# A change to a kernel

A Trainium2 kernel in raw Bass. Each change is traced through the code before it is run; then its result is given, and at the end why.

## The inputs

From the reference program:

~~~python
kernel_name = 'mk_macaron_d2_jaxref_r8_4b9b11'
~~~

The reference program's inputs, by name, type and shape:

~~~text
L0_attn_x: float32 [8, 512, 128]
L0_attn_ln1_g: float32 [128]
L0_attn_ln1_b: float32 [128]
L0_attn_ln2_g: float32 [128]
L0_attn_ln2_b: float32 [128]
L0_attn_Wq: float32 [128, 128]
L0_attn_bq: float32 [128]
L0_attn_Wk: float32 [128, 128]
L0_attn_bk: float32 [128]
L0_attn_Wv: float32 [128, 128]
L0_attn_bv: float32 [128]
L0_attn_Wi: float32 [128, 1]
L0_attn_bi: float32 [1]
L0_attn_Wf: float32 [128, 1]
L0_attn_bf: float32 [1]
L0_attn_Wo: float32 [128, 128]
L0_attn_bo: float32 [128]
L0_attn_W1: float32 [128, 384]
L0_attn_b1: float32 [384]
L0_attn_W2: float32 [384, 128]
L0_attn_b2: float32 [128]
L0_ffn_norm_w: float32 [128]
L0_ffn_w1: float32 [512, 128]
L0_ffn_w3: float32 [512, 128]
L0_ffn_w2: float32 [128, 512]
L0_ffn_gate_w: float32 [8, 128]
L0_ffn_a1: float32 [8, 16, 128]
L0_ffn_b1: float32 [8, 512, 16]
L0_ffn_a3: float32 [8, 16, 128]
L0_ffn_b3: float32 [8, 512, 16]
L0_ffn_a2: float32 [8, 16, 512]
L0_ffn_b2: float32 [8, 128, 16]
L1_attn_Wk: float32 [128, 128]
L1_attn_Wq: float32 [128, 128]
L1_attn_Wv: float32 [128, 128]
L1_attn_Wa: float32 [128, 128]
L1_attn_Wb: float32 [128, 128]
L1_ffn_centroids: float32 [8, 128]
L1_ffn_ln_g: float32 [8, 128]
L1_ffn_ln_b: float32 [8, 128]
L1_ffn_w1: float32 [8, 128, 512]
L1_ffn_b1: float32 [8, 512]
L1_ffn_w2: float32 [8, 512, 128]
L1_ffn_b2: float32 [8, 128]
~~~

## The kernel

This version passes the check below. Parts that the changes do not touch are left out, as marked.

~~~python
from contextlib import ExitStack
import numpy as np
import concourse.bass as bass
from concourse import mybir
F32 = mybir.dt.float32
F32R = mybir.dt.float32r
BF16 = mybir.dt.bfloat16
I32 = mybir.dt.int32
ALU = mybir.AluOpType
ACT = mybir.ActivationFunctionType
AX = mybir.AxisListType.X
P = 128
T = 4
S = P * T
NCH = 8
E = 8
R = 16
J = 4
# ... lines 19 to 22 left out
NT = NCH * S // P + E
# ... lines 24 to 26 left out
STAGES = [("l0f", 0), ("l0a", 0), ("l0f", 1), ("l1f", 0), ("l1a", 0), ("l1f", 1)]
class Sem:
    def __init__(self, sem, per_chunk=1):
        self.sem, self.k = sem, per_chunk
    def __call__(self, g, n=None, ago=0):
        v = g * self.k + ((self.k if n is None else n) - ago * self.k)
        return self.sem, (max(v, 0) if isinstance(v, int) else v)
class Item:
    def __init__(self, c, p, q, count, unit, call, stage):
        self.c, self.p, self.g, self.h = c, p, c + count * call, q + count // unit * call
        self.gs, self.stage = c + count * stage, stage
def step(s, count, unit, lanes, call, stage, body, i=None):
    def item(s):
        if i is None:
            return Item(s, s % unit, s // unit, count, unit, call, stage) if 0 <= s < count else None
        return Item(unit * i + s, s % unit, i + s // unit, count, unit, call, stage)
    body(*[item(s - n) for n in range(lanes)])
def pipeline(eng, count, unit, lanes, call, stage, body, first=0, skip=0, early=()):
    args = (count, unit, lanes, call, stage, body)
    first = max(lanes, unit, first)
    rounds = (count - first) // unit
    for s in range(skip, first):
        step(s, *args)
    if rounds > 0:
        with eng.Fori(0, rounds) as i:
            for s in range(first, first + unit):
                step(s, *args, i)
    for s in range(first + unit * rounds, count + lanes - 1):
        for at, run in early:
            if at == s:
                run()
        step(s, *args)
def build(nc, d, out):
    with ExitStack() as ctx:
        def sb(name, shape, dt=F32):
            return ctx.enter_context(nc.sbuf_tensor(name, shape, dt))
        def sem(name, per_chunk=1):
            return Sem(ctx.enter_context(nc.semaphore(name)), per_chunk)
        def tok(ap):
            return ap.rearrange("p (t d) -> p t d", t=T)
        bank = [ctx.enter_context(nc.psum_tensor(f"bank{i}", [P, S], F32)) for i in range(8)]
        x = sb("x", [P, NCH * T, P])
        ident = sb("ident", [P, P]); ident_bf = sb("ident_bf", [P, P], BF16)
        neghalf = sb("neghalf", [P, T])
        pri = sb("pri", [P, T, E])
        w2 = sb("w2", [P, J, P])
        gate = sb("gate", [P, E]); normw = sb("normw", [P, 1])
        a1 = sb("a1", [P, P]); a3 = sb("a3", [P, P]); a2 = sb("a2", [P, J, P])
# ... lines 75 to 97 left out
        sil = [sb(f"sil{i}", [P, S]) for i in range(2)]
        act_ = [[sb(f"act{s}{i}", [P, S]) for i in range(2)] for s in range(2)]
# ... lines 100 to 103 left out
        hT, gi, gf, go = tT, sil[0], sil[1], act_[0][0]
        iv, num, den, oaT = act_[0][1], act_[1][0], act_[1][1], gab[0][1]
# ... lines 106 to 111 left out
        region = sb("region", [P, E]); one8 = sb("one8", [P, E]); tile_i = sb("tile_i", [P, NT], I32)
        tile_no = sb("tile_no", [P, NT])
# ... lines 114 to 119 left out
        cnt = sb("cnt", [P, E]); cnt_i = sb("cnt_i", [P, E], I32); nt_i = sb("nt_i", [P, E], I32); ntf = sb("ntf", [P, E])
        ends = sb("ends", [P, E]); jump = sb("jump", [P, E]); past = sb("past", [P, NT, E]); hop = sb("hop", [P, NT, E])
        tab = sb("tab", [P, 2, NT]); tab_e = sb("tab_e", [P, NT], I32); tab_row = sb("tab_row", [P, NT], I32)
        pad_i = sb("pad_i", [P, E], I32)
        rf = [sb(f"rf{i}", [P, 2, T]) for i in range(2)]
# ... lines 125 to 131 stand in the diff
        rows_in = nc.dram_tensor("rows_in", [NROWS, W], F32, kind="Internal").ap()
        rows_out = nc.dram_tensor("rows_out", [NCH * S + 2 * E * P, P], F32, kind="Internal").ap()
        yT, zT, pr_, pT = tT, mT[0], [act_[0][0], act_[0][1]], [act_[1][0], act_[1][1]]
        vu = [z, h2]
        mxr = sb("mxr", [P, 2]); nmx = sb("nmx", [P, 2]); rs = sb("rs", [P, 2]); rsi = sb("rsi", [P, T])
        tick = sb("tick", [P, 1]); held = sb("held", [P, 3])
        with nc.sbuf_tensor("split", [P, 29 * S], F32R) as split:
            def parts(n, width=S):
                return tuple(split[:, (n + k) * S:(n + k) * S + width] for k in range(2))
            w1s, w3s, b1s, b3s = parts(0), parts(2), parts(4), parts(6)
            a1s, a3s = (tuple(split[:, 8 * S + (k + i) * P:8 * S + (k + i + 1) * P] for k in range(2)) for i in (0, 2))
# ... lines 143 to 149 stand in the diff
        loads = whole(
            ("wif", wif), ("wv", wv), ("wo", wo), ("wm1", wm1),
            ("bm1", bm1), ("wm2", wm2), ("wk_l1", wk_l1), ("wq_l1", wq_l1), ("wv_l1", wv_l1), ("waT", waT), ("wbT", wbT),
# ... lines 153 to 160 stand in the diff
        routing_constants = sem("routing_constants", 6 + E)
        prod_ready, prod_saved, scaled, spread, weight_high, weight_low = (
            sem("prod_ready"), sem("prod_saved"), sem("scaled"), sem("spread"), sem("weight_high"), sem("weight_low"))
        x_done, bn_done, stats_ready = sem("x_done"), sem("bn_done", 4), sem("stats_ready")
        scale_steps, normed, transposed = sem("scale_steps", 2), sem("normed"), sem("transposed")
# ... lines 166 to 189 left out
        arrived = sem("arrived")
        carried_s, carried_o, ids_ready = sem("carried_s"), sem("carried_o"), sem("ids_ready")
        routing_reset, inv_steps = sem("routing_reset"), sem("inv_steps", 2)
        numbered, factors = sem("numbered"), sem("factors")
# ... lines 194 to 201 stand in the diff
        sc_ready, max_done, nmax_done, exp_done, pT_ready, pT_saved = (
            sem(n, 4) for n in ("sc_ready", "max_done", "nmax_done", "exp_done", "pT_ready", "pT_saved"))
        rsum_done, ao_ready, ao_done = sem("rsum_done", 4), sem("ao_ready", 4), sem("ao_done", 4)
        block = ctx.enter_context(nc.Block())
        STEPS = [(0, 0), (1, 0), (0, 1), (1, 1), (2, 0), (3, 0), (2, 1), (3, 1)]
        LAST = [STEPS.index((j, 1)) + 1 for j in range(J)]
# ... lines 208 to 211 left out
        def expert_of(eng, tile):
            return eng.value_load(tab_e[0:1, bass.ds(tile.c, 1)], min_val=0, max_val=E - 1)
        LANES = {"l0f": 4, "l0a": 6, "l1f": 3, "l1a": 3}
        UNIT = {"l0f": 2, "l0a": 2, "l1f": 4, "l1a": 2}
        def steps_early(stage):
            if stage in (-1, len(STAGES) - 1) or STAGES[stage][0] == "l1f" or STAGES[stage + 1][0] == "l1a":
                return 0
            return 2 if STAGES[stage][0] == "l0f" and STAGES[stage + 1][0] == "l0a" else 1
        def run_stage(eng, stage, bodies):
            def args(n):
                kind, call = STAGES[n]
                return NCH, UNIT[kind], LANES[kind], call, n, bodies[kind]
            n = steps_early(stage)
            end = NCH + LANES[STAGES[stage][0]] - 1
            early = [(end - n + k, lambda k=k: step(k, *args(stage + 1))) for k in range(n)]
            first = NCH if STAGES[stage][0] == "l1f" else 0
            pipeline(eng, *args(stage), first=first, skip=steps_early(stage - 1), early=early)
# ... lines 229 to 241 stand in the diff
            else:
                eng.wait_ge(*x_done(NCH * stage, ago=1))
        def first_chunk(ch):
            return ch.stage == 0 and isinstance(ch.c, int) and ch.c == 0
        def xc(ch):
            return x[:, bass.ds(ch.c * T, T), :]
        def fl(ap):
            return ap.rearrange("p t d -> p (t d)")
        kept_pe, kept_act, kept_dve = [], [], []
        @block.sync
        def _(sp):
            o = out.rearrange("a s d -> (a s) d").rearrange("(n p) d -> p n d", p=P)
            xd = d["x"].rearrange("(n p) d -> p n d", p=P)
            sp.dma_start(x[:, 0:T, :], xd[:, 0:T, :]).then_inc(x0_loaded.sem, 16)
            for dst, src in ffn_loads:
                sp.dma_start(dst, src).then_inc(ffn_loaded.sem, 16)
            sp.dma_start(x[:, T:, :], xd[:, T:, :]).then_inc(x_loaded.sem, 16)
            for dst, src in loads:
                sp.dma_start(dst, src).then_inc(weights_loaded.sem, 16)
            sp.wait_ge(*routing_constants(0))
            sp.dma_start(rows_in[EXTRA:, :].rearrange("(n p) d -> p n d", p=P), zrow[:, E:, :]).then_inc(extra_zeroed.sem, 16)
            sp.wait_ge(*x_done(NCH * max(n for n, (kind, _) in enumerate(STAGES) if kind == "l0f") + NCH - 1))
            for dst, src in late_loads:
                sp.dma_start(dst, src).then_inc(late_loaded.sem, 16)
            for call in range(CALLS):
                sp.wait_ge(*ends_ready(call))
                for e, r in enumerate(window(sp, pad_i, 0, E, EXTRA - P)):
                    sp.dma_start(rows_in[bass.ds(r, P), :], zrow[:, e, :]).then_inc(padded.sem, 16)
                sp.wait_ge(*tabs_ready(call))
                sp.wait_ge(*padded(call))
                for i in range(4):
# ... lines 273 to 294 stand in the diff
                    sp.dma_start(got[p], rows_out[bass.ds(c * S, S), :].rearrange("(t p) d -> p t d", p=P)
                                 ).then_inc(fetched[p].sem, 16)
                def store(c):
                    sp.dma_start(o[:, bass.ds(c * T, T), :], x[:, bass.ds(c * T, T), :]).then_inc(x_stored.sem, 16)
                final = call == CALLS - 1 and STAGES[-1][0] == "l1f"
                for p in range(2):
                    fetch(p, p)
                with sp.Fori(0, NCH // 2 - 1) as i:
                    for p in range(2):
                        sp.wait_ge(*arrived(2 * i + (p + NCH * call)))
# ... lines 305 to 307 left out
                if final:
                    for c in range(NCH - 2, NCH):
                        sp.wait_ge(*arrived(c + NCH * call))
                        store(c)
            if STAGES[-1][0] != "l1f":
                for c in range(NCH):
                    sp.wait_ge(*x_done(c + NCH * (len(STAGES) - 1)))
                    store(c)
            sp.wait_ge(x_stored.sem, 16 * NCH)
        @block.tensor
        def _(pe):
            mm, tr = nc.tensor.matmul, nc.tensor.transpose
            def transpose4(dst, src):
                for t in range(T):
                    last = tr(bank[dst][:, t * P:(t + 1) * P], src(t), ident[:, :])
                return last
            pe.wait_ge(*constants(0))
            def mm3(dst, w, m, start, stop, **more):
                mm(dst, w[0], m[0], start=start, stop=False, **more)
                mm(dst, w[0], m[1], start=False, stop=False, **more)
                return mm(dst, w[1], m[0], start=False, stop=stop, **more)
            def products():
# ... lines 330 to 338 stand in the diff
                        return
                    (j, s), g, p = STEPS[k - 1], main.g, main.p
                    f = slice(j * P, (j + 1) * P)
                    if k == 1:
# ... lines 343 to 357 left out
                def down(j):
# ... lines 359 to 365 left out
                    for s in range(2):
                        mm(bank[BV[s]][:, :], a2[:, j, :], act_[s][j % 2][:, :], start=j == 0, stop=j == J - 1)
                    pe.wait_ge(*summed(g, j + 1))
                    mm(bank[BOUT][:, :], w2[:, j, :], gsum[j % 2][:, :], start=j == 0, stop=False
                       ).then_inc(hidden_used.sem, 1)
                def mask(n, src):
# ... lines 372 to 375 left out
                    for t in range(T):
                        if n < 2:
                            last = mm(bank[BMISC][:, t * P:(t + 1) * P], src(t), ident_bf[:, :], start=True, stop=True)
                        else:
                            last = tr(bank[BMISC][:, t * P:(t + 1) * P], src(t), ident[:, :])
# ... lines 381 to 395 left out
                if tail is not None:
                    pe.wait_ge(*r_ready(tail.g))
                    mm(bank[BOUT][:, :], b2[:, :], rr[:, :], start=False, stop=True).then_inc(out_ready.sem, 1)
# ... lines 399 to 406 left out
                if pre is not None:
# ... lines 408 to 410 left out
                    for t in range(T):
                        last = mm(bank[BMISC][:, t * E:(t + 1) * E], tT[pre.p][:, t * P:(t + 1) * P], gate[:, :],
# ... lines 413 to 427 left out
                mask(2, lambda t: wts[:, t:t + 1].to_broadcast([P, P]))
# ... lines 429 to 434 left out
            def l0_attn(st, pre, gat, nrm, up, dn):
                if nrm is not None:
# ... lines 437 to 440 left out
                    for t in range(T):
                        last = mm(bank[6][:, t:t + 1], den[0:1, t * P:(t + 1) * P], ones[0:1, 0:1], start=True, stop=True)
                    last.then_inc(oab_ready.sem, 1)
                if gat is not None:
# ... lines 445 to 447 left out
                    for b, w in ((1, wi_b), (2, wf_b), (3, wo), (0, wv)):
                        mm(bank[b][:, :], w[:, :], hT[gat.p][:, :], start=True, stop=True).then_inc(gates_ready.sem, 1)
# ... lines 450 to 452 left out
                if dn is not None:
                    pe.wait_ge(*m_squared(dn.g))
                    pe.wait_ge(*x_done(dn.gs, ago=1))
                    for j in range(JM):
                        last = mm(bank[4][:, :], wm2[:, j, :], msq[j][:, :], start=j == 0, stop=j == JM - 1)
# ... lines 458 to 465 left out
                if up is not None:
# ... lines 467 to 470 left out
                    for j in range(JM):
                        if j == 2:
                            pe.wait_ge(*m_saved(g, 1))
                        mm(bank[5 + j % 2][:, :], wm1[:, j * P:(j + 1) * P], h2T[:, :], start=True, stop=True
# ... lines 475 to 478 left out
            def route(st, pre, srt):
                if srt is not None:
# ... lines 481 to 483 left out
                    for t in range(T):
                        last = mm(bank[7][:, t * E:(t + 1) * E], xnT[p][:, t * P:(t + 1) * P], cen[:, :],
# ... lines 486 to 491 left out
                if srt is not None:
                    pe.wait_ge(*top1_done(g))
                    pe.wait_ge(*rank_read(g, ago=1))
                    for t in range(T + 1):
                        for u in range(min(t + 1, T)):
# ... lines 497 to 525 stand in the diff
                    last.then_inc(o_ready.sem, 1)
            def l1_attn(st, pre, main):
                def rows(n):
                    if main is None:
                        return
                    g, p = main.g, main.p
                    if n < T:
                        pe.wait_ge(*exp_done(g, n - 1))
                        mm(bank[n % 2][:, :], zT[p][:, n * P:(n + 1) * P], yT[p][:, :], start=True, stop=True
# ... lines 535 to 540 left out
                    if n >= 2:
# ... lines 542 to 544 left out
                        for t in range(T):
                            last = mm(bank[4 + k][:, 0:P], pT[k][:, t * P:(t + 1) * P], vu[p][:, t, :],
# ... lines 547 to 556 left out
                if pre is not None:
                    pe.wait_ge(*yT_saved(pre.g))
                    mm(bank[7][:, :], gmat[:, :], yT[pre.p][:, :], start=True, stop=True).then_inc(zT_ready.sem, 1)
                rows(4)
                if pre is not None:
                    pe.wait_ge(*zT_saved(pre.g))
                    for t in range(T):
                        last = mm(bank[7][:, t * P:(t + 1) * P], yT[pre.p][:, t * P:(t + 1) * P], wuT[:, :],
# ... lines 565 to 567 left out
            for stage, (kind, call) in enumerate(STAGES):
                before_stage(pe, stage)
                if kind == "l0a":
                    pe.wait_ge(spread.sem, 2)
                run_stage(pe, stage, {"l0f": l0_ffn, "l0a": l0_attn, "l1f": route, "l1a": l1_attn})
                if kind == "l1f":
                    if call == 0:
# ... lines 575 to 581 stand in the diff
            act.wait_ge(ffn_loaded.sem, 16 * len(ffn_loads))
            def products():
                act.wait_ge(weights_loaded.sem, 16 * len(loads))
                act.wait_ge(prod_ready.sem, 2)
# ... lines 586 to 591 stand in the diff
                    if main is None:
                        return
                    g = main.g
                    act.wait_ge(*h1_ready(g, k))
                    act.wait_ge(*act_done(g, k - 2))
                    af(sil[(k - 1) % 2][:, :], bank[BH1[STEPS[k - 1][0] % 2]][:, :], ACT.Silu).then_inc(silu_done.sem, 1)
                def mask(n, dst, **affine):
# ... lines 599 to 604 left out
                    af(dst[:, :], bank[BMISC][:, :], ACT.Copy, **affine).then_inc(maskT_saved.sem, 1)
                silu(1)
                silu(2)
                if tail is not None:
                    act.wait_ge(*out_ready(tail.g))
                    act.wait_ge(*back_ready(tail.g, ago=1))
                    af(oT[:, :], bank[BOUT][:, :], ACT.Copy).then_inc(outT_saved.sem, 1)
                if pre is not None:
                    act.wait_ge(*transposed(pre.gs))
                    act.wait_ge(*hidden_used(pre.g, ago=2))
                    af(tT[pre.p][:, :], bank[BMISC][:, :], ACT.Copy, scale=normw[:, 0:1])
                    af(ts[pre.p][0], bank[BMISC][:, :], ACT.Copy, scale=normw[:, 0:1]).then_inc(t_ready.sem, 1)
                    if first_chunk(pre):
                        for dst, w, f in SPLITS:
                            af(dst[0], w[:, :], ACT.Copy, scale=f).then_inc(weight_high.sem, 1)
                        af(b2[:, :], b2[:, :], ACT.Copy, scale=LORA).then_inc(scaled.sem, 1)
                silu(3)
                silu(4)
                if pre is not None:
                    act.wait_ge(*delta(pre.g))
                    act.wait_ge(*maskT_ready(pre.g, ago=1))
                    af(th[:, :], dlt[:, :], ACT.Tanh, scale=0.5).then_inc(tanh_done.sem, 1)
                    act.wait_ge(*tanh_done(pre.g))
                    af(wts[:, :], th[:, :], ACT.Copy, scale=-0.5, bias=0.5).then_inc(slot_w.sem, 1)
# ... lines 629 to 633 left out
                mask(3, wT[pre.p][1] if pre is not None else None, scale=-1.0, bias=1.0)
                silu(7)
                silu(8)
                if pre is not None:
                    g, p = pre.g, pre.p
                    act.wait_ge(*h3_ready(g, ago=2))
                    for i in range(2):
                        for k, (dst, src) in enumerate(((uas[p][i][0], ua[i]), (uds[p][i][0], ud[i]))):
                            act.wait_ge(*u_masked(g, 2 * i + k + 1))
                            af(dst, src[:, :], ACT.Copy).then_inc(u_high.sem, 1)
            def l0_attn(st, pre, gat, nrm, up, dn):
                if gat is not None:
                    g = gat.g
                    act.wait_ge(*oa_ready(g, ago=1))
                    for n, (b, dst, bias) in enumerate(((1, gi, bif[:, 0:1]), (2, gf, bif[:, 1:2]), (3, go, vecs[:, 5:6]))):
                        act.wait_ge(*gates_ready(g, n + 1))
                        af(dst[:, :], bank[b][:, :], ACT.Sigmoid, bias=bias).then_inc(gates_saved.sem, 1)
                if up is not None:
                    act.wait_ge(*h2T_ready(up.g))
                    af(h2T[:, :], bank[7][:, :], ACT.Identity, bias=vecs[:, 3:4], scale=vecs[:, 2:3]).then_inc(h2T_saved.sem, 1)
                if dn is not None:
                    act.wait_ge(*mo_ready(dn.g))
                    act.wait_ge(*mback_ready(dn.g, ago=1))
                    af(moT[:, :], bank[4][:, :], ACT.Identity, bias=vecs[:, 6:7]).then_inc(moT_saved.sem, 1)
                if pre is not None and isinstance(pre.c, int) and pre.c == 0:
                    act.wait_ge(weights_loaded.sem, 16 * len(loads))
                    for n, w in enumerate((wi_b, wf_b)):
                        af(w[:, :], wif[:, n:n + 1].to_broadcast([P, P]), ACT.Copy).then_inc(spread.sem, 1)
                if pre is not None:
                    act.wait_ge(*transposed(pre.gs))
                    act.wait_ge(*gates_ready(pre.g, ago=2))
                    af(hT[pre.p][:, :], bank[7][:, :], ACT.Identity, bias=vecs[:, 1:2], scale=vecs[:, 0:1]
                       ).then_inc(hT_saved.sem, 1)
                if up is not None:
                    g = up.g
                    act.wait_ge(*m_leaky(g, ago=1))
                    for j in range(JM):
                        act.wait_ge(*m_ready(g, j + 1))
                        af(mpre[j][:, :], bank[5 + j % 2][:, :], ACT.Identity, bias=bm1[:, j:j + 1]).then_inc(m_saved.sem, 1)
                if up is not None:
                    act.wait_ge(*mo_ready(g, ago=1))
                    for j in range(JM):
                        act.wait_ge(*m_leaky(g, j + 1))
                        af(msq[j][:, :], mlk[j][:, :], ACT.Square).then_inc(m_squared.sem, 1)
            def route(st, pre, srt):
                if pre is not None:
                    act.wait_ge(*transposed(pre.gs))
                    act.wait_ge(*aff_ready(pre.g, ago=2))
                    af(xnT[pre.p % 2][:, :], bank[6][:, :], ACT.Copy).then_inc(xnT_saved.sem, 1)
                if srt is not None:
                    act.wait_ge(*alpha_arg(srt.g))
                    act.wait_ge(*alpha_ready(srt.g, ago=1))
                    af(alt[:, :], ala[:, :], ACT.Tanh, scale=0.5).then_inc(alpha_tanh.sem, 1)
                if pre is not None:
                    act.wait_ge(*factors(pre.g))
                    for t in range(T):
# ... lines 690 to 708 stand in the diff
                        return
                    g = main.g
                    if n < T:
                        k = n % 2
# ... lines 713 to 715 left out
                        af(pr_[k][:, :], bank[k][:, :], ACT.Exp, bias=nmx[:, k:k + 1], accum_out=rs[:, k:k + 1]
                           ).then_inc(exp_done.sem, 1)
                    if 1 <= n <= T:
# ... lines 719 to 721 left out
                        af(pT[k][:, :], bank[2 + k][:, :], ACT.Copy).then_inc(pT_saved.sem, 1)
                rows(0)
                if pre is not None:
                    act.wait_ge(*transposed(pre.gs))
                    act.wait_ge(*ao_ready(pre.g, ago=2))
                    af(yT[pre.p][:, :], bank[7][:, :], ACT.Copy).then_inc(yT_saved.sem, 1)
# ... lines 728 to 730 left out
                if pre is not None:
                    act.wait_ge(*zT_ready(pre.g))
                    af(zT[pre.p][:, :], bank[7][:, :], ACT.Copy).then_inc(zT_saved.sem, 1)
                rows(4)
                if pre is not None:
                    act.wait_ge(*v_ready(pre.g))
                    af(fl(vu[pre.p]), bank[7][:, :], ACT.Copy).then_inc(v_saved.sem, 1)
            for stage, (kind, call) in enumerate(STAGES):
                before_stage(act, stage)
                run_stage(act, stage, {"l0f": l0_ffn, "l0a": l0_attn, "l1f": route, "l1a": l1_attn})
                if kind == "l1f":
# ... lines 742 to 748 stand in the diff
            bc = lambda ap: ap.unsqueeze(2).to_broadcast([P, T, E])
            def aggregate(g, halves, tmp, meanvar, done, ready, squares):
                even, odd = (lambda n: halves[:, :, n]), (lambda n: halves[:, :, 3 + n])
                dve.wait_ge(*done(g, 1))
                v.tensor_tensor(tmp[:, 0, :], even(1), odd(1), ALU.add)
                v.tensor_tensor(tmp[:, 1, :], even(1), odd(1), ALU.subtract)
                v.tensor_tensor(tmp[:, 2, :], even(2), odd(2), ALU.add).then_inc(done.sem, 1)
# ... lines 756 to 759 left out
                v.scalar_tensor_tensor(meanvar[:, :, 1], tmp[:, 2, :], 1.0 / P, tmp[:, 3, :], ALU.mult, ALU.add
                                       ).then_inc(done.sem, 1)
                dve.wait_ge(*done(g, 4))
                for dst, f, c in squares:
                    last = v.tensor_scalar(dst, meanvar[:, :, 1], f, c, ALU.mult, ALU.add)
                last.then_inc(ready.sem, 1)
            def statistics(st, eps2, rows=(1, 3)):
                if st is None:
                    return
                if st.stage:
                    dve.wait_ge(*x_done(st.gs, ago=NCH))
                elif isinstance(st.c, int) and st.c == 1:
# ... lines 772 to 796 left out
            def l0_ffn(st, pre, main, tail):
                def hidden(k):
# ... lines 799 to 804 left out
                    a = act_[s][j % 2]
                    v.tensor_tensor(a[:, :], bank[BH3[j % 2]][:, :], sil[(k - 1) % 2][:, :], ALU.mult).then_inc(act_done.sem, 1)
# ... lines 807 to 811 left out
                def top2(s):
# ... lines 813 to 823 left out
                    else:
                        dve.wait_ge(*onehots(g, 1))
                        link(v.scalar_tensor_tensor(lg2[:, :, :], oh[0][:, :, :, 0], -3e38, lg[:, :, :], ALU.mult, ALU.add), 5)
# ... lines 827 to 830 left out
                    for t in range(T):
                        last = v.tensor_tensor(oh[s][:, t, :, :], pr[:, t, :].unsqueeze(2).to_broadcast([P, E, R]),
                                               mx[:, 2 * s + 1, t:t + 1].unsqueeze(2).to_broadcast([P, E, R]), ALU.is_equal)
# ... lines 834 to 849 left out
                if tail is not None:
                    dve.wait_ge(*back_ready(tail.g))
                    v.scalar_tensor_tensor(xc(tail), tok(bank[BOUT][:, :]), 0.5, xc(tail), ALU.mult, ALU.add
# ... lines 853 to 869 left out
                if main is not None:
# ... lines 871 to 877 left out
                    v.tensor_tensor(rr[:, :], r1[:, :], r2[:, :], ALU.add).then_inc(r_ready.sem, 1)
            def l0_attn(st, pre, gat, nrm, up, dn):
# ... lines 880 to 886 left out
                if nrm is not None:
# ... lines 888 to 890 left out
                    v.tensor_scalar(denc[:, 0, :], bank[6][:, 0:T], EPS_DEN, None, ALU.add).then_inc(den_steps.sem, 1)
# ... lines 892 to 894 left out
                    for t in range(T):
                        last = v.scalar_tensor_tensor(z[:, t, :], bank[5][:, t * P:(t + 1) * P], denc[:, 1, t:t + 1],
                                                      ys[nrm.p][:, t, :], ALU.mult, ALU.add)
# ... lines 898 to 906 left out
                if gat is not None:
# ... lines 908 to 912 left out
                    v.scalar_tensor_tensor(iv[:, :], bank[0][:, :], vecs[:, 4:5], gi[:, :], ALU.add, ALU.mult
                                           ).then_inc(scan_steps.sem, 1)
                    v.tensor_tensor_scan(den[:, :], gf[:, :], gi[:, :], 0.0, ALU.mult, ALU.add).then_inc(scan_steps.sem, 1)
                    dve.wait_ge(*scan_steps(g, 1))
                    v.tensor_tensor_scan(num[:, :], gf[:, :], iv[:, :], 0.0, ALU.mult, ALU.add).then_inc(scan_steps.sem, 1)
# ... lines 918 to 924 left out
                if dn is not None:
                    dve.wait_ge(*mback_ready(dn.g))
                    dve.wait_ge(*z_added(dn.g))
                    v.tensor_tensor(xc(dn), tok(bank[4][:, :]), xc(dn), ALU.add).then_inc(x_done.sem, 1)
                statistics(st, EPS_LN)
            def route(st, pre, srt):
                normalise(pre, 3, False, scattered[pre.p](pre.h, ago=1) if pre is not None else None)
                if pre is not None:
                    p = pre.p % 2
                    dve.wait_ge(*x_done(pre.gs, ago=2))
                    v.tensor_scalar(rf[p][:, 0, :], sc[p][:, 1, :], 0.5, 1.0, ALU.mult, ALU.add)
                    v.scalar_tensor_tensor(rf[p][:, 1, :], mv[p][:, :, 0], -0.5, sc[p][:, 1, :], ALU.mult, ALU.mult
                                           ).then_inc(factors.sem, 1)
                    v.tensor_copy(yw[pre.p][:, :, P:W], token[:, bass.ds(pre.c * T, T)].unsqueeze(2)).then_inc(numbered.sem, 1)
# ... lines 939 to 956 left out
                if srt is not None:
                    dve.wait_ge(*rank_ready(g))
                    dve.wait_ge(*top1_done(g))
                    v.tensor_tensor(pos[:, :, :], bank[5][:, 0:T * E].rearrange("p (t e) -> p t e", t=T),
                                    nxt[:, :].unsqueeze(1).to_broadcast([P, T, E]), ALU.add).then_inc(row_steps.sem, 1)
                    dve.wait_ge(*row_steps(g, 1))
                    v.tensor_tensor(nxt[:, :], bank[5][:, T * E:T * E + E], nxt[:, :], ALU.add).then_inc(rank_read.sem, 1)
                    v.tensor_tensor(pos[:, :, :], pos[:, :, :], oh1[p][:, :, :], ALU.mult).then_inc(row_steps.sem, 1)
                    dve.wait_ge(*row_steps(g, 2))
                    v.tensor_reduce(slot[:, :], pos[:, :, :], AX, ALU.add).then_inc(row_steps.sem, 1)
# ... lines 967 to 970 left out
                    v.tensor_scalar(alpha[:, bass.ds(srt.c * T, T)], alt[:, :], 0.25, 0.25, ALU.mult, ALU.add
                                    ).then_inc(alpha_ready.sem, 1)
            def tables(call):
                def link(ins, n):
                    ins.then_inc(tab_steps.sem, 1)
                    dve.wait_ge(*tab_steps(call, n))
                dve.wait_ge(*alpha_ready(NCH * call + NCH - 1))
                v.tensor_copy(pad_i[:, :], nxt[:, :]).then_inc(ends_ready.sem, 1)
                link(v.tensor_tensor(cnt[:, :], nxt[:, :], region[:, :], ALU.subtract), 1)
                link(v.tensor_scalar(cnt_i[:, :], cnt[:, :], float(P - 1), None, ALU.add), 2)
                link(v.tensor_scalar(nt_i[:, :], cnt_i[:, :], P.bit_length() - 1, None, ALU.arith_shift_right), 3)
                link(v.tensor_copy(ntf[:, :], nt_i[:, :]), 4)
                v.tensor_scalar(jump[:, :], ntf[:, :], float(-P), float(REGION), ALU.mult, ALU.add)
                link(v.tensor_tensor_scan(ends[:, :], one8[:, :], ntf[:, :], 0.0, ALU.mult, ALU.add), 5)
                over_e = lambda ap, n=NT: ap.unsqueeze(1).to_broadcast([P, n, E])
                link(v.tensor_tensor(past[:, :, :], tile_no[:, :].unsqueeze(2).to_broadcast([P, NT, E]), over_e(ends[:, :]),
                                     ALU.is_ge), 6)
                v.tensor_reduce(tab[:, 0, :], past[:, :, :], AX, ALU.add)
                link(v.tensor_tensor(hop[:, :, :], past[:, :, :], over_e(jump[:, :]), ALU.mult), 7)
                link(v.tensor_reduce(tab[:, 1, :], hop[:, :, :], AX, ALU.add), 8)
# ... lines 991 to 1012 stand in the diff
                    return
                dve.wait_ge(*fetched[ch.p](ch.h))
                for t in range(T):
                    xt = xc(ch)[:, t, :]
                    last = v.scalar_tensor_tensor(xt, got[ch.p][:, t, :], alpha[:, bass.ds(ch.c * T + t, 1)], xt,
                                                  ALU.mult, ALU.add)
                last.then_inc(arrived.sem, 1)
                dve.wait_ge(*arrived(ch.g))
            def l1_attn(st, pre, main):
                def rows(n):
# ... lines 1023 to 1036 left out
                    if n >= 2:
# ... lines 1038 to 1040 left out
                        v.scalar_tensor_tensor(xi, bank[4 + n % 2][:, 0:P], rsi[:, n - 2:n - 1], xi, ALU.mult, ALU.add
# ... lines 1042 to 1056 left out
            for stage, (kind, call) in enumerate(STAGES):
                if kind == "l1f":
                    dve.wait_ge(*routing_constants(0))
                    v.tensor_copy(nxt[:, :], region[:, :]).then_inc(routing_reset.sem, 1)
                    dve.wait_ge(*routing_reset(call))
                run_stage(dve, stage, {"l0f": l0_ffn, "l0a": l0_attn, "l1f": route, "l1a": l1_attn})
# ... lines 1063 to 1070 stand in the diff
        def _(pool):
            pool.memset(ident[:, :], 0.0).then_inc(zeroed.sem, 1)
            pool.wait_ge(zeroed.sem, 1)
            pool.affine_select(out=ident[:, :], in_=ident[:, :], compare_op=ALU.not_equal, fill=1.0, base=0,
                               pattern=[[-1, P]], channel_multiplier=1).then_inc(constants.sem, 1)
            pool.memset(neghalf[:, :], -0.5).then_inc(constants.sem, 1)
            pool.wait_ge(constants.sem, 1)
            pool.tensor_copy(ident_bf[:, :], ident[:, :]).then_inc(constants.sem, 1)
# ... lines 1079 to 1090 left out
            def l0_ffn(st, pre, main, tail):
                def total(j):
# ... lines 1093 to 1097 left out
                    pool.tensor_tensor(out=gsum[j % 2][:, :], in0=gab[0][j % 2][:, :], in1=gab[1][j % 2][:, :], op=ALU.add
# ... lines 1099 to 1129 left out
            def l0_attn(st, pre, gat, nrm, up, dn):
                if nrm is not None:
                    g = nrm.g
                    pool.wait_ge(*z_ready(g))
                    pool.tensor_tensor(out=xc(nrm), in0=xc(nrm), in1=z[:, :, :], op=ALU.add).then_inc(z_added.sem, 1)
# ... lines 1135 to 1144 left out
            def carry_wait(ready, g, done, n):
                pool.wait_ge(*done(g, ago=1))
                pool.wait_ge(*ready(g))
                pool.tensor_tensor(out=held[:, n:n + 1], in0=one8[:, 0:1], in1=one8[:, 0:1], op=ALU.mult).then_inc(done.sem, 1)
            def route(st, pre, srt):
                scales(st)
                if srt is not None:
                    carry_wait(rows_ready, srt.g, carried_s, 1)
# ... lines 1153 to 1163 stand in the diff
                for e in range(E):
                    pool.memset(region[:, e:e + 1], float(e * REGION)).then_inc(routing_constants.sem, 1)
                pool.memset(one8[:, :], 1.0).then_inc(routing_constants.sem, 1)
                pool.memset(zrow[:, :, 0:P], 0.0).then_inc(routing_constants.sem, 1)
                pool.memset(lower[:, :], 1.0).then_inc(zeroed.sem, 1)
# ... lines 1169 to 1171 left out
                pool.iota(tile_i[:, :], pattern=[[1, NT]], base=0, channel_multiplier=0).then_inc(zeroed.sem, 1)
# ... lines 1173 to 1177 left out
                pool.tensor_copy(zrow[:, :, P:W], token_i[:, NCH * T:].unsqueeze(2)).then_inc(routing_constants.sem, 1)
                pool.wait_ge(*routing_constants(0))
            for stage, (kind, call) in enumerate(STAGES):
                run_stage(pool, stage, {"l0f": l0_ffn, "l0a": l0_attn, "l1f": route, "l1a": l1_attn})
# ... lines 1182 to 1188 stand in the diff
    i = {n: np.asarray(a) for n, a in inputs.items()}
    f, a, m, t = "L0_ffn_", "L0_attn_", "L1_ffn_", "L1_attn_"
    D = P
    lay = {
        "x": i["L0_attn_x"].reshape(-1, D),
        "w1": i[f + "w1"].T, "w3": i[f + "w3"].T,
        "w2": i[f + "w2"].T.reshape(J, P, D).transpose(1, 0, 2),
        "gate": i[f + "gate_w"].T, "normw": i[f + "norm_w"].reshape(D, 1),
        "a1": i[f + "a1"].reshape(E * R, D).T, "a3": i[f + "a3"].reshape(E * R, D).T,
        "a2": i[f + "a2"].reshape(E * R, J, P).transpose(2, 1, 0),
        "b1": i[f + "b1"].transpose(0, 2, 1).reshape(E * R, J * P),
        "b3": i[f + "b3"].transpose(0, 2, 1).reshape(E * R, J * P),
# ... lines 1201 to 1208 left out
        "e1": i[m + "w1"].transpose(1, 0, 2), "eb1": i[m + "b1"].reshape(1, -1),
        "e2": i[m + "w2"].reshape(E, J, P, D).transpose(2, 0, 1, 3), "eb2": i[m + "b2"].reshape(1, -1),
# ... lines 1211 to 1218 left out
~~~

## The check

Each version is built for the chip and then run in the instruction-level simulator with its race detector on. The run must end, and the outputs must be finite and agree with the reference within bounds. A version can fail by a data race, a semaphore race, a deadlock, NaN or inf, wrong values, a read of memory that it has not written, or a refusal by the build. The simulator fills memory that was never written with NaN and refuses most reads of bytes that still belong to an earlier tile.

## Change 1, to the kernel above

~~~diff
--- before.py
+++ after.py
@@ -125,7 +125,7 @@
         eb2b = sb("eb2b", [P, E, P])
         xin = [sb(f"xin{i}", [P, W]) for i in range(4)]
         xlT = [sb(f"xlT{i}", [P, P]) for i in range(2)]
-        hb, hbT = sil, [act_[0][0], act_[0][1]]
+        hbT = [act_[0][0], act_[0][1]]
         ob = [sb(f"ob{i}", [P, P]) for i in range(4)]
         ids = [sb(f"ids{i}", [P, 1], I32) for i in range(4)]
         got = [yn4[2], yn4[3]]
@@ -143,7 +143,8 @@
             ts = [parts(9), parts(11)]
             uas = [[parts(13 + 8 * p + 2 * i) for i in range(2)] for p in range(2)]
             uds = [[parts(17 + 8 * p + 2 * i) for i in range(2)] for p in range(2)]
-        e1 = sb("e1", [P, E, J * P]); e2 = sb("e2", [P, E, J, P]); eb1b = sb("eb1b", [P, E, J * P])
+        e1 = [sb(f"e1{i}", [P, J * P]) for i in range(4)]; e2 = sb("e2", [P, E, J, P])
+        eb1r = sb("eb1r", [E * J, P]); eb1T = sb("eb1T", [P, E, J])
         whole = lambda *pairs: [(t[tuple([slice(None)] * len(d[n].shape))], d[n]) for n, t in pairs]
         ffn_loads = whole(("normw", normw), ("gate", gate), ("a1", a1), ("a3", a3), ("b1", b1), ("w1", w1), ("b3", b3),
                           ("w3", w3), ("a2", a2), ("w2", w2), ("b2", b2))
@@ -153,8 +154,7 @@
             ("cen", cen), ("lng", lng), ("lnb", lnb))
         loads += [(vecs[:, 0:7], d["vecs"]), (bif[:, :], d["bif"].to_broadcast([P, 2])),
                   (eb2b[:, :, :].rearrange("p e d -> p (e d)"), d["eb2"].to_broadcast([P, E * P]))]
-        late_loads = whole(("e1", e1), ("e2", e2)) + [
-            (eb1b[:, :, :].rearrange("p e f -> p (e f)"), d["eb1"].to_broadcast([P, E * J * P]))]
+        late_loads = [(e2[:, :, :, :], d["e2"]), (eb1r[:, :], d["eb1"].rearrange("o (n p) -> (o n) p", p=P))]
         ffn_loaded, weights_loaded, late_loaded = sem("ffn_loaded"), sem("weights_loaded"), sem("late_loaded")
         x0_loaded, x_loaded, x_stored = sem("x0_loaded"), sem("x_loaded"), sem("x_stored")
         zeroed, constants = sem("zeroed"), sem("constants", 4 + E)
@@ -194,8 +194,9 @@
         ends_ready, tab_steps, tabs_ready = sem("ends_ready"), sem("tab_steps", 8), sem("tabs_ready")
         extra_zeroed, padded = sem("extra_zeroed", 16), sem("padded", 16 * E)
         tile_in = [sem(f"tile_in{i}", 16) for i in range(4)]
-        tile_T, xlT_saved, hid_ready, hb_ready, hbT_ready, hbT_saved, o_ready, ob_ready = (
-            sem(n) for n in ("tile_T", "xlT_saved", "hid_ready", "hb_ready", "hbT_ready", "hbT_saved", "o_ready", "ob_ready"))
+        wts_in = [sem(f"wts_in{i}", 16) for i in range(4)]
+        tile_T, xlT_saved, hid_ready, relu_act, relu_dve, o_ready, ob_ready = (
+            sem("tile_T"), sem("xlT_saved"), sem("hid_ready", 2), sem("relu_act"), sem("relu_dve"), sem("o_ready"), sem("ob_ready"))
         tile_out = [sem(f"tile_out{i}", 16) for i in range(4)]
         yT_saved, zT_ready, zT_saved, v_ready, v_saved = (
             sem("yT_saved"), sem("zT_ready"), sem("zT_saved"), sem("v_ready"), sem("v_saved"))
@@ -229,13 +230,13 @@
         def window(eng, row, first, n, most):
             return nc.values_load_multi_w_load_instructions(row[0:1, bass.ds(first, n)], engines=(eng.engine,),
                                                             min_val=0, max_val=most)[1]
-        def experts(eng, kept, n0, n3, *tiles):
-            if n0 is None or isinstance(n0.c, int):
-                return [expert_of(eng, t) if t is not None else None for t in tiles]
-            at = n0.p
+        def experts(eng, kept, lanes, *wanted):
+            if lanes[-1] is None or isinstance(lanes[-1].c, int):
+                return [expert_of(eng, t) if t is not None else None for t in wanted]
+            at, n = lanes[0].p, len(lanes) - 1
             if at == 0:
-                kept[:] = window(eng, tab_e, n3.c, 6 if n0 not in tiles else 7, E - 1)
-            return [kept[at + {n3: 0, n0: 3}.get(t, 2)] for t in tiles]
+                kept[:] = window(eng, tab_e, lanes[-1].c, 4 + n, E - 1)
+            return [kept[at + n - lanes.index(t)] for t in wanted]
         def before_stage(eng, stage):
             if stage in AFTER:
                 eng.wait_ge(*ob_ready(NT * (STAGES[stage - 1][1] + 1), ago=1))
@@ -273,22 +274,27 @@
                     sp.wait_ge(*scattered[i](NCH // 4 * (call + 1), ago=1))
                 if call == 0:
                     sp.wait_ge(*extra_zeroed(0))
-                def load(t, b, r=None):
+                def load(t, b, r=None, e=None):
                     if r is None:
                         r = sp.value_load(tab_row[0:1, bass.ds(t, 1)], min_val=0, max_val=NROWS - P)
+                        e = expert_of(sp, Item(t, b, t, NT, 4, call, 0))
                     sp.dma_start(xin[b][:, :], rows_in[bass.ds(r, P), :]).then_inc(tile_in[b].sem, 16)
+                    sp.dma_start(e1[b][:, :], d["e1"][:, bass.ds(e, 1), :].rearrange("p a f -> p (a f)")
+                                 ).then_inc(wts_in[b].sem, 16)
                 for b in range(4):
                     load(b, b)
-                def next_load(t, b, r=None):
+                def next_load(t, b, r=None, e=None):
                     sp.wait_ge(*tile_T(t + NT * call))
                     sp.wait_ge(*ids_ready(t + NT * call))
-                    load(t + 4, b, r)
+                    sp.wait_ge(*hid_ready(t + NT * call))
+                    load(t + 4, b, r, e)
                 for b in range(4):
                     next_load(b, b)
                 with sp.Fori(0, NT // 4 - 2) as i:
                     starts = window(sp, tab_row, 4 * i + 8, 4, NROWS - P)
+                    owners = window(sp, tab_e, 4 * i + 8, 4, E - 1)
                     for b in range(4):
-                        next_load(4 * i + (4 + b), b, starts[b])
+                        next_load(4 * i + (4 + b), b, starts[b], owners[b])
                 for b in range(4):
                     sp.wait_ge(*tile_out[b](NT // 4 * (call + 1), ago=1))
                 def fetch(c, p):
@@ -330,9 +336,11 @@
                 pe.wait_ge(weights_loaded.sem, 16 * len(loads))
                 mm(bank[0][:, 0:P], waT[:, :], wk_l1[:, :], start=True, stop=True).then_inc(prod_ready.sem, 1)
                 mm(bank[1][:, 0:P], wv_l1[:, :], wbT[:, :], start=True, stop=True).then_inc(prod_ready.sem, 1)
+                pe.wait_ge(late_loaded.sem, 16 * len(late_loads))
+                tr(bank[3][:, 0:E * J], eb1r[:, :], ident[0:E * J, 0:E * J]).then_inc(prod_ready.sem, 1)
                 pe.wait_ge(prod_saved.sem, 1)
                 mm(bank[2][:, 0:P], wq_l1[:, :], wak[:, :], start=True, stop=True).then_inc(prod_ready.sem, 1)
-                pe.wait_ge(prod_saved.sem, 3)
+                pe.wait_ge(prod_saved.sem, 4)
             def l0_ffn(st, pre, main, tail):
                 def hidden(k):
                     if main is None:
@@ -497,29 +505,29 @@
                             last = mm(bank[5][:, t * E:(t + 1) * E], (lower if u == t else ones)[:, :], oh1[p][:, u, :],
                                       start=u == 0, stop=u == min(t, T - 1))
                     last.then_inc(rank_ready.sem, 1)
-            def expert(n0, n1, n2, n3):
-                e_n1, e_n3 = experts(pe, kept_pe, n0, n3, n1, n3)
+            def expert(n0, n1, n2):
+                e_n2, = experts(pe, kept_pe, (n0, n1, n2), n2)
                 if n1 is not None:
-                    p, e = n1.p % 2, e_n1
+                    p = n1.p % 2
                     pe.wait_ge(*xlT_saved(n1.g))
-                    pe.wait_ge(*hb_ready(n1.g, ago=2))
-                    mm(bank[p][:, :], xlT[p][:, :], e1[:, bass.ds(e, 1), :].rearrange("p a f -> p (a f)"),
-                       start=True, stop=True).then_inc(hid_ready.sem, 1)
+                    pe.wait_ge(*wts_in[n1.p](n1.h))
+                    for j in range(J):
+                        if j == 0:
+                            pe.wait_ge(*relu_act(n1.g, ago=2))
+                        if j == 2:
+                            pe.wait_ge(*relu_dve(n1.g, ago=2))
+                        last = mm(bank[2 * p + j // 2][:, (j % 2) * P:(j % 2 + 1) * P], e1[n1.p][:, j * P:(j + 1) * P], xlT[p][:, :], start=True, stop=True)
+                        if j % 2:
+                            last.then_inc(hid_ready.sem, 1)
                 if n0 is not None:
                     pe.wait_ge(*tile_in[n0.p](n0.h))
                     pe.wait_ge(*xlT_saved(n0.g, ago=2))
                     tr(bank[4 + n0.p % 2][:, 0:P], xin[n0.p][:, 0:P], ident[:, :]).then_inc(tile_T.sem, 1)
                 if n2 is not None:
-                    p = n2.p % 2
-                    pe.wait_ge(*hb_ready(n2.g))
-                    pe.wait_ge(*hbT_saved(n2.g, ago=2))
-                    for j in range(J):
-                        last = tr(bank[2 + p][:, j * P:(j + 1) * P], hb[p][:, j * P:(j + 1) * P], ident[:, :])
-                    last.then_inc(hbT_ready.sem, 1)
-                if n3 is not None:
-                    p, e = n3.p % 2, e_n3
-                    pe.wait_ge(*hbT_saved(n3.g))
-                    pe.wait_ge(*ob_ready(n3.g, ago=2))
+                    p, e = n2.p % 2, e_n2
+                    pe.wait_ge(*relu_act(n2.g))
+                    pe.wait_ge(*relu_dve(n2.g))
+                    pe.wait_ge(*ob_ready(n2.g, ago=2))
                     for j in range(J):
                         last = mm(bank[6 + p][:, 0:P], hbT[p][:, j * P:(j + 1) * P],
                                   e2[:, bass.ds(e, 1), j, :].rearrange("p a d -> p (a d)"), start=j == 0, stop=j == J - 1)
@@ -575,7 +583,7 @@
                         products()
                     pe.wait_ge(*tabs_ready(call))
                     pe.wait_ge(late_loaded.sem, 16 * len(late_loads))
-                    pipeline(pe, NT, 4, 4, call, stage, expert, first=8)
+                    pipeline(pe, NT, 4, 3, call, stage, expert, first=8)
         @block.scalar
         def _(act):
             af = nc.scalar.activation
@@ -586,6 +594,8 @@
                 af(wak[:, :], bank[0][:, 0:P], ACT.Copy).then_inc(prod_saved.sem, 1)
                 af(wuT[:, :], bank[1][:, 0:P], ACT.Copy).then_inc(prod_saved.sem, 1)
                 act.wait_ge(prod_ready.sem, 3)
+                af(eb1T[:, :, :].rearrange("p e j -> p (e j)"), bank[3][:, 0:E * J], ACT.Copy).then_inc(prod_saved.sem, 1)
+                act.wait_ge(prod_ready.sem, 4)
                 af(gmat[:, :], bank[2][:, 0:P], ACT.Copy).then_inc(prod_saved.sem, 1)
             def l0_ffn(st, pre, main, tail):
                 def silu(k):
@@ -690,19 +700,22 @@
                         xt, f = xc(pre)[:, t, :], rf[pre.p % 2]
                         last = af(xt, xt, ACT.Identity, bias=f[:, 1, t:t + 1], scale=f[:, 0, t:t + 1])
                     last.then_inc(x_done.sem, 1)
-            def expert(n0, n1, n2, n3):
-                e_n0, = experts(act, kept_act, n0, n3, n0)
+            def expert(n0, n1, n2):
+                e_n0, e_n1 = experts(act, kept_act, (n0, n1, n2), n0, n1)
                 if n0 is not None:
                     p, e = n0.p % 2, e_n0
                     act.wait_ge(*tile_T(n0.g))
                     act.wait_ge(*hid_ready(n0.g, ago=2))
                     af(xlT[p][:, :], bank[4 + p][:, 0:P], ACT.Identity, bias=lnb[:, bass.ds(e, 1)], scale=lng[:, bass.ds(e, 1)]
                        ).then_inc(xlT_saved.sem, 1)
-                if n2 is not None:
-                    p = n2.p % 2
-                    act.wait_ge(*hbT_ready(n2.g))
-                    act.wait_ge(*o_ready(n2.g, ago=2))
-                    af(hbT[p][:, :], bank[2 + p][:, :], ACT.Relu).then_inc(hbT_saved.sem, 1)
+                if n1 is not None:
+                    p, e = n1.p % 2, e_n1
+                    act.wait_ge(*hid_ready(n1.g, 1))
+                    act.wait_ge(*o_ready(n1.g, ago=2))
+                    for j in range(2):
+                        last = af(hbT[p][:, j * P:(j + 1) * P], bank[2 * p][:, j * P:(j + 1) * P], ACT.Relu,
+                                  bias=eb1T[:, bass.ds(e, 1), j])
+                    last.then_inc(relu_act.sem, 1)
             def l1_attn(st, pre, main):
                 def rows(n):
                     if main is None:
@@ -742,7 +755,8 @@
                     if call == 0:
                         products()
                     act.wait_ge(*tabs_ready(call))
-                    pipeline(act, NT, 4, 4, call, stage, expert, first=8)
+                    act.wait_ge(prod_saved.sem, 4)
+                    pipeline(act, NT, 4, 3, call, stage, expert, first=8)
         @block.vector
         def _(dve):
             v = nc.vector
@@ -991,22 +1005,24 @@
                 v.tensor_scalar(tab_e[:, :], tab[:, 0, :], float(E - 1), None, ALU.min)
                 v.scalar_tensor_tensor(tab_row[:, :], tile_no[:, :], float(P), tab[:, 1, :], ALU.mult, ALU.add
                                        ).then_inc(tabs_ready.sem, 1)
-            def expert(n0, n1, n2, n3):
-                e_n1, e_n3 = experts(dve, kept_dve, n0, n3, n1, n3)
+            def expert(n0, n1, n2):
+                e_n1, e_n2 = experts(dve, kept_dve, (n0, n1, n2), n1, n2)
                 if n1 is not None:
                     dve.wait_ge(*tile_in[n1.p](n1.h))
                     dve.wait_ge(*tile_out[n1.p](n1.h, ago=1))
                     v.tensor_copy(ids[n1.p][:, :], xin[n1.p][:, P:W]).then_inc(ids_ready.sem, 1)
                     p, e = n1.p % 2, e_n1
                     dve.wait_ge(*hid_ready(n1.g))
-                    dve.wait_ge(*hbT_ready(n1.g, ago=2))
-                    v.tensor_tensor(hb[p][:, :], bank[p][:, :], eb1b[:, bass.ds(e, 1), :].rearrange("p a f -> p (a f)"), ALU.add
-                                    ).then_inc(hb_ready.sem, 1)
-                if n3 is not None:
-                    p, e = n3.p % 2, e_n3
-                    dve.wait_ge(*o_ready(n3.g))
-                    dve.wait_ge(*tile_out[n3.p](n3.h, ago=1))
-                    v.tensor_tensor(ob[n3.p][:, :], bank[6 + p][:, 0:P], eb2b[:, bass.ds(e, 1), :].rearrange("p a d -> p (a d)"), ALU.add
+                    dve.wait_ge(*o_ready(n1.g, ago=2))
+                    for j in range(2, J):
+                        last = v.tensor_scalar(hbT[p][:, j * P:(j + 1) * P], bank[2 * p + 1][:, (j - 2) * P:(j - 1) * P],
+                                               eb1T[:, bass.ds(e, 1), j], 0.0, ALU.add, ALU.max)
+                    last.then_inc(relu_dve.sem, 1)
+                if n2 is not None:
+                    p, e = n2.p % 2, e_n2
+                    dve.wait_ge(*o_ready(n2.g))
+                    dve.wait_ge(*tile_out[n2.p](n2.h, ago=1))
+                    v.tensor_tensor(ob[n2.p][:, :], bank[6 + p][:, 0:P], eb2b[:, bass.ds(e, 1), :].rearrange("p a d -> p (a d)"), ALU.add
                                     ).then_inc(ob_ready.sem, 1)
             def arrive(ch):
                 if ch is None:
@@ -1063,8 +1079,8 @@
                 if kind == "l1f":
                     tables(call)
                     dve.wait_ge(*tabs_ready(call))
-                    dve.wait_ge(late_loaded.sem, 16 * len(late_loads))
-                    pipeline(dve, NT, 4, 4, call, stage, expert, first=8)
+                    dve.wait_ge(prod_saved.sem, 4)
+                    pipeline(dve, NT, 4, 3, call, stage, expert, first=8)
             if STAGES[-1][0] == "l1f":
                 pipeline(dve, NCH, 2, 1, CALLS - 1, stage, arrive)
         @block.gpsimd
@@ -1153,11 +1169,11 @@
                     for t in range(T):
                         pool.indirect_dma_start(rows_in[:, :], bass.IndirectOffsetOnAxis(slot_i[srt.p][:, t:t + 1], 0),
                                                 yw[srt.p][:, t, :], None).then_inc(scattered[srt.p].sem, 16)
-            def expert(n0, n1, n2, n3):
-                if n3 is not None:
-                    carry_wait(ob_ready, n3.g, carried_o, 2)
-                    pool.indirect_dma_start(rows_out[:, :], bass.IndirectOffsetOnAxis(ids[n3.p][:, 0:1], 0), ob[n3.p][:, :], None
-                                            ).then_inc(tile_out[n3.p].sem, 16)
+            def expert(n0, n1, n2):
+                if n2 is not None:
+                    carry_wait(ob_ready, n2.g, carried_o, 2)
+                    pool.indirect_dma_start(rows_out[:, :], bass.IndirectOffsetOnAxis(ids[n2.p][:, 0:1], 0), ob[n2.p][:, :], None
+                                            ).then_inc(tile_out[n2.p].sem, 16)
             def l1_attn(st, pre, main):
                 scales(st, rows=(1,))
             def constants_for_routing():
@@ -1182,7 +1198,7 @@
                 if stage == 0:
                     constants_for_routing()
                 if kind == "l1f":
-                    pipeline(pool, NT, 4, 4, call, stage, expert, first=8)
+                    pipeline(pool, NT, 4, 3, call, stage, expert, first=8)
 def kernel(**inputs):
     import concourse.bacc as bacc
     from concourse.bass_utils import run_bass_kernel_spmd as run
~~~

### Trace

1. The hunks, in the diff's order.
 - Aliases: `hb` on `sil` goes away; `hbT` stays on `act_[0][0]`, `act_[0][1]`.
 - SBUF: `e1` becomes four [P, 512] buffers, `eb1b` is replaced by `eb1r` [32, P] and `eb1T` [P, E, J].
 - `late_loads`: two entries instead of three.
 - Semaphores: new `wts_in[4]`, `relu_act`, `relu_dve`; `hid_ready` counts 2 per tile; three others removed.
 - `experts`: index arithmetic for three lanes.
 - SP: `load` also brings an expert's `e1`; `next_load` waits on `hid_ready`.
 - PE `products`: a transpose into bank 3; waits renumbered. PE `expert`: transposed hidden product into banks 0-3.
 - ACT: saves `eb1T`, applies Relu to chunks 0 and 1. DVE: add-and-max on chunks 2 and 3, output add one lane earlier.
 - Pool: output scatter one lane earlier. All expert pipelines use 3 lanes.

2. Space. `e1` and `eb1b` took 16 KiB each per partition. Now the four `e1` buffers take 8 KiB, and `eb1r` and `eb1T` add well under 1 KiB. Use falls.
 These buffers are allocated after `split` is freed, so they may overlay it. SP writes `eb1r` and `e2` only after `x_done` of chunk 23 (value 24), the end of the last l0f stage. `e1[b]` is written later on the same queue after `tabs_ready`. ACT writes `eb1T` after the PE transpose, which follows `late_loaded`. So every overlay write follows the use of `split`.

3. Bias layout. `d["eb1"]` is [1, 4096]; `"o (n p) -> (o n) p"` with p=128 gives 32 rows, row n = 4e+j. The transpose has input [32, 128], identity [32, 32] and output [128, 32], F32 into an F32 bank. ACT copies it flat to `eb1T`, so `eb1T[p, e, j]` = eb1[e, 128j+p]. This is the bias per partition that a transposed hidden chunk needs.

4. `products` counts. PE raises `prod_ready` to 1 and 2, then 3 with the transpose. ACT passes `prod_ready` 2 and raises `prod_saved` to 1 and 2. PE passes `prod_saved` 1, and its bank 2 matmul makes `prod_ready` 4. ACT passes 3, copies bank 3 (`prod_saved` 3), passes 4, copies `gmat` (`prod_saved` 4). PE waits for 4.
 Could the new `late_loaded` wait close a cycle? SP sends `late_loads` after the stage 2 `x_done` only, while `products` comes after stage 3's `run_stage`. No cycle. The count is `16 * len(late_loads)` = 32 for two DMAs.
 Could bank 3 still be read? Its earlier users belong to l0f or l0a, whose last x is complete before route ends. PE's next write to banks 0-3 follows `prod_saved` 4, so ACT's reads are over.
 ACT and DVE both wait `prod_saved` 4 before reading `eb1T`. DVE no longer needs `late_loaded`, since it reads no late-loaded buffer.

5. Hidden arithmetic. `e1[b][:, jP:(j+1)P]` is [d, f] stationary and `xlT` [d, token] moving, giving [f, token]. Chunks go to bank `2p + j//2`, columns `(j%2)*128`. ACT reads bank 2p columns 0 and 128 for j=0,1; DVE reads bank 2p+1 at `(j-2)*P` for j=2,3. `hbT` columns jP match PE's later `hbT[p][:, j*P:...]` with `e2[:, e, j, :]`. ACT computes relu(h+b), DVE `ALU.add` then `ALU.max` with 0.0: the same function.
 Does the second `start=True` in one bank spoil the first chunk? The Trainium skill's PSUM page says it clears bits and not data, and the first group is a single finished matmul. Closed.

6. Bank collisions. For tile g, ACT waits `hid_ready(g, 1)` = 2g+1, raised by j=1, when PE has left bank 2p for bank 2p+1. DVE waits 2g+2. PE refills bank 2p for tile g+2 after `relu_act` g+1, and bank 2p+1 after `relu_dve` g+1 (before j=2). ACT and DVE never share a bank. Bank 4+p is guarded by `xlT_saved(ago=2)`, bank 6+p by `ob_ready(ago=2)`.
 Each Relu pair increments only at its last instruction; the skill's PSUM page gives ScalarE and VectorE queues as strict FIFO.

7. SBUF reuse. `hbT[p]`: both writers wait `o_ready(ago=2)`, so PE has read tile g-2. Their column halves are disjoint, and PE waits both `relu_act` and `relu_dve`. `xlT[p]`: ACT waits `hid_ready(n0.g, ago=2)` = 2(g-2)+2, both halves of tile g-2. `ids` and `ob` keep their `tile_out(ago=1)` waits.
 In l1a, `pr_` reuses `act_[0]`. PE's last `hbT` reads precede the final `ob_ready`; conversely, in call 1 DVE's first `hbT` write follows `hid_ready` from PE, which has passed all the l1a transposes of `pr_`.

8. `e1` streaming. NT = 40, so h runs 0..9 in call 0 and 10..19 in call 1. Tile 0 waits `wts_in[0]` ≥ 16, tile 4 ≥ 32, tile 39 `wts_in[3]` ≥ 160. SP loads 0..3, the next four calls load 4..7, and i=0..7 loads 8..39 from windows at 4i+8. The last window is 36..39. Overwriting `e1[b]` with tile t+4 follows `hid_ready(t)` at its full 2t+2, and that PE product had waited for the previous DMA, so one DMA per semaphore is in flight. Between calls SP waits every `tile_out`.
 `tab_e` is read by SP after `tabs_ready`, each read coming before the DMA that depends on it; DVE rewrites it only in call 1's `tables`, after the expert chain. The DRAM slice [P, 1, 512] flattens to [P, 512], with e at most 7.

9. `experts` window. In the loop, s=8, i=0: n0.c=8, n2.c=6, window of 4+2=6 is tiles 6..11. ACT at p=0 takes n0 at index 2 (tile 8), n1 at index 1 (tile 7); PE takes n2 at index 0. At p=3, n0 is index 5 (tile 11). Last round i=7: n2.c=34, tiles 34..39, inside NT. Steps 40 and 41 have integer c and use `expert_of`; steps 0 and 1 have `lanes[-1]` None and do the same. All indices close.

10. Deadlock. At step s PE needs `xlT_saved(s-1)` (ACT step s-1), relus of s-3 (steps s-2), then for tile s-2 the relus made at ACT and DVE step s-1, and `ob_ready(s-4)` from DVE step s-2. ACT step s-1 needs `tile_T(s-1)` and `hid_ready(s-2)`, both from PE step s-1, and `o_ready(s-4)` from step s-2. DVE step s-1 needs the same plus `tile_out(s-6)`. SP loads t+4 after PE step t+1 and DVE step t+1, while PE wants `xin` at step t+4 and weights at t+5. Every edge points backwards. `lanes` is 3 on all four engines, and 40+2 steps drain each.

11. Other limits. Net semaphores rise by three; the full count depends on lines left out. SP keeps eight register values per loop trip, the number its `pad_i` window already loads. Scalars like `eb1T[:, bass.ds(e, 1), j]` are [P, 1] SBUF F32 operands, legal on both engines, with at most one PSUM tensor input each.

12. No fault was found. The riskiest new access is the per-tile overwrite of `e1[b]`, closed by `sp.wait_ge(*hid_ready(t + NT * call))` with `hid_ready` at 2 per tile and by `wts_in[n1.p](n1.h)` on the reader. Remaining doubt is register or semaphore supply in unseen lines. The forecast is that the version passes.

Verdict before the run: it passes the check (chance of passing: 88 in 100).

### Result

The version passed the check. It also gave the right result on a Trainium2 chip.

## Why change 1 passed

A near version failed with a data race:

~~~text
PsumBankConflict: PSUM bank conflict (core 0): Activation READ(bank0) and the earlier DVE READ(bank0) both use PSUM bank 0, partitions 0-31, and nothing orders them: the earlier instruction is DVE instruction #1647 and engine Activation is only synchronized with DVE instructions through #1644.
[cut]
~~~

From that version to this one:

~~~diff
--- before.py
+++ after.py
@@ -517,5 +517,5 @@
                         if j == 2:
                             pe.wait_ge(*relu_dve(n1.g, ago=2))
-                        last = mm(bank[p][:, j * P:(j + 1) * P], e1[n1.p][:, j * P:(j + 1) * P], xlT[p][:, :], start=True, stop=True)
+                        last = mm(bank[2 * p + j // 2][:, (j % 2) * P:(j % 2 + 1) * P], e1[n1.p][:, j * P:(j + 1) * P], xlT[p][:, :], start=True, stop=True)
                         if j % 2:
                             last.then_inc(hid_ready.sem, 1)
@@ -714,5 +714,5 @@
                     act.wait_ge(*o_ready(n1.g, ago=2))
                     for j in range(2):
-                        last = af(hbT[p][:, j * P:(j + 1) * P], bank[p][:, j * P:(j + 1) * P], ACT.Relu,
+                        last = af(hbT[p][:, j * P:(j + 1) * P], bank[2 * p][:, j * P:(j + 1) * P], ACT.Relu,
                                   bias=eb1T[:, bass.ds(e, 1), j])
                     last.then_inc(relu_act.sem, 1)
@@ -1016,5 +1016,5 @@
                     dve.wait_ge(*o_ready(n1.g, ago=2))
                     for j in range(2, J):
-                        last = v.tensor_scalar(hbT[p][:, j * P:(j + 1) * P], bank[p][:, j * P:(j + 1) * P],
+                        last = v.tensor_scalar(hbT[p][:, j * P:(j + 1) * P], bank[2 * p + 1][:, (j - 2) * P:(j - 1) * P],
                                                eb1T[:, bass.ds(e, 1), j], 0.0, ALU.add, ALU.max)
                     last.then_inc(relu_dve.sem, 1)
~~~

The riskiest place is the split of one tile's Relu between two engines. ACT waits `hid_ready(n1.g, 1)`, which is 2g+1, and DVE waits 2g+2. Nothing orders the two engines' reads of the same tile, so only the bank choice keeps them apart. PE writes `bank[2 * p + j // 2]`: chunks 0 and 1 go to bank 2p, chunks 2 and 3 to bank 2p+1. ACT reads `bank[2 * p]` and DVE reads `bank[2 * p + 1]`.

In the near version all three engines used `bank[p]`. The columns were disjoint but the bank was one. The message reports an Activation READ and an earlier DVE READ of bank0, with Activation synchronized only through DVE #1644 while the reader is #1647. The likely pair is the Relu `af` and the DVE `tensor_scalar`; the message does not name their lines.

The rule is in both the message and the Trainium skill's PSUM page: two engines on one bank and quadrant at once collide, reads against reads included.

The same split keeps PE clear. It moves to bank 2p+1 after the increment that releases ACT, and it refills each bank only after `relu_act(n1.g, ago=2)` or `relu_dve(n1.g, ago=2)`.

The trace in hindsight. The forecast was right. Step 6 decided it: separate banks for the ACT and DVE reads, with the refill waits. It did not say that two reads alone collide, the rule the near version broke.

Step 10 is false in "DVE step s-1 needs the same plus tile_out(s-6)". DVE does not wait on `tile_T`. It waits `tile_in` and `tile_out(s-6)`, `hid_ready(s-2)`, `o_ready(s-4)`, then `o_ready(s-3)` and `tile_out(s-7)`. The edges still close no cycle.

Step 4 rested on left-out lines for bank 3's earlier users. Step 11 left semaphore and register supply open; the build and the run settle that for this version.

To carry over. When one engine's PSUM evacuation is split between ScalarE and VectorE, check that each half lies in its own bank or quadrant, or that a wait orders the two, since disjoint columns of one bank and quadrant still collide even when both only read.
